# A change to a kernel

A Trainium2 kernel in Tile for eight cores. Each change is traced through the code before it is run; then its result is given, and at the end why.

## The reference

~~~python
import numpy as np
import jax
import jax.numpy as jnp
def _softmax(x, axis=-1):
    return jax.nn.softmax(x, axis=axis)
def _gelu(x):
    return jax.nn.gelu(x, approximate=True)
def _silu(x):
    return jax.nn.silu(x)
def _sigmoid(x):
    return jax.nn.sigmoid(x)
def _layernorm(x, axis=-1, eps=1e-5):
    m = jnp.mean(x, axis=axis, keepdims=True)
    v = jnp.var(x, axis=axis, keepdims=True)
    return (x - m) / jnp.sqrt(v + eps)
def _scatter_add(tgt, idx, src, axis=0):
    return tgt.at[idx].add(src)
def _segment_sum(src, seg, n):
    return jax.ops.segment_sum(src, seg, n)
kernel_name = 'mk_rec_standalone_d1_rec_0c4865'
def setup_float32(seed: int = 0):
    np.random.seed(seed)
    _w = jnp.asarray
    def _rec_inputs():
        import jax
        import jax.numpy as jnp
        _rk = jax.random.key(0)
        r_inputs = -0.000292821 + 1.00034 * jax.random.normal(jax.random.fold_in(_rk, 1), (4096, 32, 64), jnp.float32)
        return r_inputs
    r_inputs = _rec_inputs()
    def _L0_rec_setup():
        import jax, jax.numpy as jnp
        import numpy as np
        F = 32
        def _pair_indices(f):
            i_idx, j_idx = np.triu_indices(f, k=1)
            return (jnp.asarray(i_idx), jnp.asarray(j_idx))
        key = jax.random.key(0)
        k1, k2 = jax.random.split(key)
        B, D = (2048, 64)
        P = F * (F - 1) // 2
        inputs = jax.random.normal(k1, (B, F, D), dtype=jnp.float32)
        W = jax.random.normal(k2, (P, D, D), dtype=jnp.float32) * (1.0 / np.sqrt(D))
        return {'inputs': inputs, 'W': W}
    _L0_rec_all = _L0_rec_setup()
    _L0_rec_in = {k: v for k, v in _L0_rec_all.items() if k in ('W', )}
    del _L0_rec_all
    return {
        "r_inputs": r_inputs,
        "L0_rec_W": _L0_rec_in["W"],
    }
def reference_float32(r_inputs, L0_rec_W):
    import jax
    import jax.numpy as jnp
    def _L0_rec_ref(inputs, W):
        import jax, jax.numpy as jnp
        import numpy as np
        F = 32
        def _pair_indices(f):
            i_idx, j_idx = np.triu_indices(f, k=1)
            return (jnp.asarray(i_idx), jnp.asarray(j_idx))
        i_idx, j_idx = _pair_indices(F)
        vi = inputs[:, i_idx, :]
        vj = inputs[:, j_idx, :]
        vdotw = jnp.einsum('bpd,pde->bpe', vi, W)
        inter = vdotw * vj
        B = inputs.shape[0]
        return inter.reshape(B, -1)
    y = _L0_rec_ref(r_inputs, L0_rec_W)
    return y
def setup_inputs():
    return {k: jnp.asarray(v).astype(jnp.bfloat16) for k, v in setup_float32(0).items()}
def reference(**inputs):
    out = reference_float32(**{k: v.astype(jnp.float32) for k, v in inputs.items()})
    return jax.tree.map(lambda v: v.astype(jnp.bfloat16), out)
~~~

## The kernel

This version passes the check below.

~~~python
from concourse import bass, mybir, masks
from concourse.libnrt import ArmIdentity
from concourse.kernels.custom_comms.operand import get_peer_info
GROUPS = [list(range(8))]
F, D, B = 32, 64, 4096
NT = 4
P_PAIRS = F * (F - 1) // 2
NCH = 16
CU = P_PAIRS // NCH
CC = CU * D
HP = 16
CUTS = [0, 4, 10, 16, CU]
WCUTS = [0, 4, 16, CU]
HELPER = 1
FIRST = [(1,), (2, 4, 6), (3, 5, 7)]
X_ROUND = {9: 1, 19: 2, 35: 3}
def input_shard_spec():
    return {}
def off(i):
    return i * (2 * F - i - 1) // 2
def segments(p0, p1):
    res = []
    for i in range(F - 1):
        a, b = max(p0, off(i)), min(p1, off(i + 1))
        if a < b:
            res.append((i, a - off(i), b - off(i)))
    return res
def halves(p0, p1):
    for i, j0, j1 in segments(p0, p1):
        mid = p0 // CU * CU + HP - off(i)
        for a, b in ((j0, min(j1, mid)), (max(j0, mid), j1)):
            if a < b:
                yield i, a, b
def kernel(tc, ins, outs):
    nc = tc.nc
    bf = mybir.dt.bfloat16
    f32 = mybir.dt.float32
    POOL = mybir.EngineType.Pool
    x, w, out = ins["r_inputs"], ins["L0_rec_W"], outs[0]
    xf = x.rearrange("b f d -> b (f d)")
    phys = {a.logical: a.pa for a in (ArmIdentity(k, n=128) for k in range(128))}
    with (
        tc.tile_pool(name="const", bufs=1) as cpool,
        tc.tile_pool(name="xt", bufs=2) as xtpool,
        tc.tile_pool(name="stg", bufs=5) as spool,
        tc.tile_pool(name="ps", bufs=4, space=bass.MemoryType.PSUM) as ppool,
    ):
        ident = cpool.tile([128, 128], bf, name="ident")
        W = [cpool.tile([128, (HP if c else CU) * D], bf, name=f"W{c}") for c in range(NCH)]
        xts = [cpool.tile([128, F * D], bf, name=f"x{t}") for t in range(NT)]
        xh = cpool.tile([128, F * D], bf, name="xh")
        slots = cpool.tile([128, 7, 2, CC], bf, name="slots")
        shared = [slots[:]] + [W[c][:] for c in range(1, NCH)] + [xts[t][:] for t in range(1, NT)]
        def w_at(c, p):
            p -= c * CU
            return (0, p * D) if c == 0 or p < HP else (D, (p - CU + HP) * D)
        def load_w(c, p0, p1, cond=None):
            if c > 0 and p0 == c * CU + HP:
                h, b, p0 = D, 0, p1 - HP
            else:
                h, b = w_at(c, p0)
            kw = {} if cond is None else {"cond": cond}
            return nc.scalar.dma_start(
                out=W[c][h:h + D, b:b + (p1 - p0) * D].rearrange("d (p e) -> d p e", e=D),
                in_=w[p0:p1].rearrange("p d e -> d p e"), **kw)
        with tc.collective(replica_groups=GROUPS, shared_outs=shared, sems=27) as cc:
            arr = [[None] + list(cc.sems[0:7]), [None] + list(cc.sems[7:14])]
            credit, first = cc.sems[14:16], cc.sems[16:19]
            w_sem, x_sem, local = cc.sems[19:23], cc.sems[22:26], cc.sems[26]
            masks.make_identity(nc, ident[:])
            xcut = [0] + [(p + 1) * D for p in WCUTS[1:-1]] + [F * D]
            for arm in tc.SwitchCoreId([mybir.EngineType.SP], n=128):
                row = (arm.logical % 8) * NT * 128
                for a, b in zip(xcut, xcut[1:]):
                    nc.sync.dma_start(out=xts[0][:, a:b], in_=xf[row:row + 128, a:b])
            pid = nc.sync.partition_id()
            for a, b in zip(WCUTS, WCUTS[1:]):
                load_w(0, a, b)
            pid_a = nc.scalar.partition_id()
            load_w(1, CU, CU + HP, cond=(pid_a == 0))
            def transposes(t, xT, i0, i1, copy):
                res = None
                for g in range(i0, i1, 8):
                    n = min(8, i1 - g)
                    pt = ppool.tile([128, 1024], bf, name="pt", tag="ps")
                    for q in range(n):
                        i = g + q
                        nc.tensor.transpose(pt[:, q * 128:(q + 1) * 128],
                                            xts[t][:, i * D:(i + 2) * D], ident[:])
                    res = copy(xT[:, g * 128:(g + n) * 128], pt[:, 0:n * 128])
                return res
            def compute(t, c, p0, p1, xT, stg):
                last = None
                for i, j0, j1 in halves(p0, p1):
                    h, b = w_at(c, off(i) + j0)
                    m = i if h == 0 else i - 1
                    n = (j1 - j0) * D
                    ps = ppool.tile([128, HP * D], f32, name="ps", tag="ps")
                    for s in range(0, n, 512):
                        e = min(n, s + 512)
                        nc.tensor.matmul(ps[:, s:e], lhsT=xT[h:h + D, m * 128:(m + 1) * 128],
                                         rhs=W[c][h:h + D, b + s:b + e], start=True, stop=True)
                    o = (off(i) + j0 - c * CU) * D
                    xo = (i + 1 + j0) * D
                    last = nc.vector.tensor_mul(stg[:, o:o + n], ps[:, 0:n], xts[t][:, xo:xo + n])
                return last
            def send(peer, dst, src, sem):
                cc.remote_dma(dst, src, remote_sem=sem, pid=peer.peer_pid, routing_id=peer.peer_routing_id,
                              dma_engine_mask=peer.peer_dma_mask, local_sem=local)
                cc.wait_inc(local, peer.peer_dma_mask.bit_count(), acquire_for_writing=[src], block_collective=True)
            def core_arms():
                for arm in tc.SwitchCoreId([POOL], n=128):
                    r = arm.logical % 8
                    chip = arm.logical - r
                    peers = [get_peer_info(arm.pa, phys[chip + q]) for q in range(8)]
                    back = [get_peer_info(phys[chip + q], arm.pa).peer_dma_mask.bit_count() for q in range(8)]
                    yield r, peers, back
            def exchange(k, stg, a, b, r, peers, back):
                if r == 0:
                    for q in range(1, 8):
                        cc.wait_inc(arr[k % 2][q], back[q], acquire=[slots[:, q - 1, k % 2, a:b]])
                else:
                    send(peers[0], slots[:, r - 1, k % 2, a:b], stg[:, a:b], arr[k % 2][r])
            def first_exchange(stg, a, b, r, peers, back):
                if r == 0:
                    for s, qs in enumerate(FIRST):
                        cc.wait_inc(first[s], sum(back[q] for q in qs), acquire=[slots[:, q - 1, 0, a:b] for q in qs])
                else:
                    s = [r in qs for qs in FIRST].index(True)
                    send(peers[0], slots[:, r - 1, 0, a:b], stg[:, a:b], first[s])
            def aux_w(c, h, r, peers, back):
                a = W[c][h:128, :]
                if r == 0:
                    cc.wait_inc(w_sem[c % 4], back[HELPER], acquire=[a])
                elif r == HELPER:
                    send(peers[0], a, a, w_sem[c % 4])
            def aux_x(t, r, peers, back):
                if r == 0:
                    cc.wait_inc(x_sem[t], back[HELPER], acquire=[xts[t][:]])
                elif r == HELPER:
                    send(peers[0], xts[t][:], xh[:], x_sem[t])
            rows = out.rearrange("(r t p) c -> p r t c", r=8, p=128)
            def store(q0, q1, t, k, a, b, step=1, eng=nc.sync, p=pid):
                c = k % NCH * CC
                src = stgs[k][:, a:b] if q0 == 0 else slots[:, q0 - 1:q1 - 1:step, k % 2, a:b]
                dst = rows[:, 0, t, c + a:c + b] if q0 == 0 else rows[:, q0:q1:step, t, c + a:c + b]
                eng.dma_start(out=dst, in_=src, cond=(p == 0))
            stgs = {}
            lasts = {}
            def after(load, inst):
                tc.add_manual_dep(load.ins, inst.ins.name, mybir.DependencyInfo(
                    mybir.DependencyClass.Sync, mybir.DependencyReason.DATA), reason="order")
            def load_x(dst, src, cond):
                return [nc.scalar.dma_start(out=dst[:].rearrange("p (f g d) -> p g f d", g=2, d=D)[:, g],
                                            in_=src.rearrange("p (f g d) -> p g f d", g=2, d=D)[:, g], cond=cond)
                        for g in range(2)]
            def fetch(k):
                loads = []
                if k < NCH:
                    loads.append(load_w(k, k * CU, k * CU + HP, cond=(pid_a != 0)))
                    loads.append(load_w(k, k * CU + HP, (k + 1) * CU, cond=(pid_a != 0)))
                if k + 2 in X_ROUND:
                    t = X_ROUND[k + 2]
                    loads += load_x(xts[t], xf[bass.ds(pid_a * (NT * 128) + t * 128, 128), :], pid_a != 0)
                if k + 1 in X_ROUND:
                    t = X_ROUND[k + 1]
                    loads += load_x(xh, xf[t * 128:(t + 1) * 128, :], pid_a == HELPER)
                if loads and k - 2 in lasts:
                    after(loads[0], lasts[k - 2])
            xT = xtpool.tile([128, (F - 1) * 128], bf, name="xT")
            A, E = CUTS[1] * D, CC
            stgs[0] = spool.tile([128, CC], bf, name="stg")
            stgs[1] = spool.tile([128, CC], bf, name="stg")
            copied = transposes(0, xT, 0, 1, nc.vector.tensor_copy)
            after(load_w(1, CU, CU + HP, cond=(pid_a != 0)), copied)
            load_w(1, CU + HP, 2 * CU, cond=(pid_a != 0))
            compute(0, 0, CUTS[0], CUTS[1], xT, stgs[0])
            for r, peers, back in core_arms():
                first_exchange(stgs[0], 0, A, r, peers, back)
            compute(0, 0, CUTS[1], CUTS[2], xT, stgs[0])
            compute(0, 0, CUTS[2], CUTS[3], xT, stgs[0])
            transposes(0, xT, 1, 2, nc.vector.tensor_copy)
            lasts[0] = compute(0, 0, CUTS[3], CUTS[4], xT, stgs[0])
            store(1, 2, 0, 0, 0, A, 1, nc.scalar, pid_a)
            store(2, 8, 0, 0, 0, A, 2, nc.scalar, pid_a)
            store(3, 8, 0, 0, 0, A, 2, nc.scalar, pid_a)
            for r, peers, back in core_arms():
                exchange(0, stgs[0], A, E, r, peers, back)
                aux_w(1, D, r, peers, back)
            fetch(2)
            compute(0, 1, CU, CU + HP, xT, stgs[1])
            lasts[1] = compute(0, 1, CU + HP, 2 * CU, xT, stgs[1])
            for r, peers, back in core_arms():
                exchange(1, stgs[1], 0, E, r, peers, back)
                aux_w(2, 0, r, peers, back)
            transposes(0, xT, 2, F - 1, nc.scalar.copy)
            for a, b in zip(CUTS, CUTS[1:]):
                store(0, 1, 0, 0, a * D, b * D)
            store(1, 2, 0, 0, A, E)
            store(0, 1, 0, 1, 0, HP * D)
            store(2, 3, 0, 0, A, E)
            store(4, 5, 0, 0, A, E)
            store(1, 2, 0, 1, 0, E)
            for q in (5, 6, 3):
                store(q, q + 1, 0, 0, A, E)
            store(0, 1, 0, 1, HP * D, E)
            store(7, 8, 0, 0, A, E)
            for q in (4, 5, 2, 6, 3, 7):
                store(q, q + 1, 0, 1, 0, E)
            for k in range(2, NT * NCH):
                t, c = divmod(k, NCH)
                if c == 0:
                    xT = xtpool.tile([128, (F - 1) * 128], bf, name="xT")
                    transposes(t, xT, 0, F - 1, nc.scalar.copy)
                stgs[k] = spool.tile([128, CC], bf, name="stg")
                fetch(k + 1)
                lasts[k] = compute(t, c, c * CU, (c + 1) * CU, xT, stgs[k])
                for r, peers, back in core_arms():
                    if r == 0:
                        for q in range(1, 8):
                            m = peers[q].peer_dma_mask
                            cc.remote_sem_update(credit[k % 2], pid=peers[q].peer_pid, routing_id=peers[q].peer_routing_id,
                                                 dma_engine_mask=m & -m, release=[slots[:, q - 1, k % 2, :]], local_sem=local)
                        cc.wait_inc(local, 7, block_collective=True)
                    else:
                        cc.wait_inc(credit[k % 2], 1, block_collective=True)
                    exchange(k, stgs[k], 0, E, r, peers, back)
                    if k + 1 < NCH:
                        aux_w(k + 1, 0, r, peers, back)
                    if k in X_ROUND:
                        aux_x(X_ROUND[k], r, peers, back)
                for q in range(8):
                    store(q, q + 1, t, k, 0, E)
~~~

## The check

Each version is built for the chip and then run in the instruction-level simulator with its race detector on. The run must end, and the outputs must be finite and agree with the reference within bounds. A version can fail by a data race, a semaphore race, a deadlock, NaN or inf, wrong values, a read of memory that it has not written, or a refusal by the build. The simulator fills memory that was never written with NaN and refuses most reads of bytes that still belong to an earlier tile. Tile gives a tile its slot at its first write; tiles of one tag take their slots in the order in which the code first writes them, while other ready work may be reordered; a deadlock over slots is found when the kernel is built.

## Change 1, to the kernel above

~~~diff
--- before.py
+++ after.py
@@ -9,8 +9,9 @@
 CU = P_PAIRS // NCH
 CC = CU * D
 HP = 16
-CUTS = [0, 4, 10, 16, CU]
-WCUTS = [0, 4, 16, CU]
+CUTS = [0, 4, 8, 16, 24, CU]
+LOADS = [("x", 0, 5), ("w", 0, 8), ("x", 5, 17), ("w", 8, 16), ("w", 16, 24),
+         ("x", 17, 25), ("w", 24, CU), ("x", 25, F)]
 HELPER = 1
 FIRST = [(1,), (2, 4, 6), (3, 5, 7)]
 X_ROUND = {9: 1, 19: 2, 35: 3}
@@ -50,34 +51,32 @@
         xts = [cpool.tile([128, F * D], bf, name=f"x{t}") for t in range(NT)]
         xh = cpool.tile([128, F * D], bf, name="xh")
         slots = cpool.tile([128, 7, 2, CC], bf, name="slots")
-        shared = [slots[:]] + [W[c][:] for c in range(1, NCH)] + [xts[t][:] for t in range(1, NT)]
+        shared = [slots[:]] + [W[c][:] for c in range(2, NCH)] + [xts[t][:] for t in range(1, NT)]
         def w_at(c, p):
             p -= c * CU
             return (0, p * D) if c == 0 or p < HP else (D, (p - CU + HP) * D)
-        def load_w(c, p0, p1, cond=None):
+        def load_w(c, p0, p1, cond=None, eng=nc.scalar):
             if c > 0 and p0 == c * CU + HP:
                 h, b, p0 = D, 0, p1 - HP
             else:
                 h, b = w_at(c, p0)
             kw = {} if cond is None else {"cond": cond}
-            return nc.scalar.dma_start(
+            return eng.dma_start(
                 out=W[c][h:h + D, b:b + (p1 - p0) * D].rearrange("d (p e) -> d p e", e=D),
                 in_=w[p0:p1].rearrange("p d e -> d p e"), **kw)
-        with tc.collective(replica_groups=GROUPS, shared_outs=shared, sems=27) as cc:
+        with tc.collective(replica_groups=GROUPS, shared_outs=shared, sems=28) as cc:
             arr = [[None] + list(cc.sems[0:7]), [None] + list(cc.sems[7:14])]
-            credit, first = cc.sems[14:16], cc.sems[16:19]
-            w_sem, x_sem, local = cc.sems[19:23], cc.sems[22:26], cc.sems[26]
+            credit, first = cc.sems[14:16], cc.sems[16:20]
+            w_sem, x_sem, local = cc.sems[20:24], cc.sems[23:27], cc.sems[27]
             masks.make_identity(nc, ident[:])
-            xcut = [0] + [(p + 1) * D for p in WCUTS[1:-1]] + [F * D]
             for arm in tc.SwitchCoreId([mybir.EngineType.SP], n=128):
                 row = (arm.logical % 8) * NT * 128
-                for a, b in zip(xcut, xcut[1:]):
-                    nc.sync.dma_start(out=xts[0][:, a:b], in_=xf[row:row + 128, a:b])
-            pid = nc.sync.partition_id()
-            for a, b in zip(WCUTS, WCUTS[1:]):
-                load_w(0, a, b)
+                for kind, a, b in LOADS:
+                    if kind == "w":
+                        load_w(0, a, b, eng=nc.sync)
+                    else:
+                        nc.sync.dma_start(out=xts[0][:, a * D:b * D], in_=xf[row:row + 128, a * D:b * D])
             pid_a = nc.scalar.partition_id()
-            load_w(1, CU, CU + HP, cond=(pid_a == 0))
             def transposes(t, xT, i0, i1, copy):
                 res = None
                 for g in range(i0, i1, 8):
@@ -104,47 +103,56 @@
                     xo = (i + 1 + j0) * D
                     last = nc.vector.tensor_mul(stg[:, o:o + n], ps[:, 0:n], xts[t][:, xo:xo + n])
                 return last
-            def send(peer, dst, src, sem):
+            pending = [[] for _ in range(8)]
+            def send(r, peer, dst, src, sem):
                 cc.remote_dma(dst, src, remote_sem=sem, pid=peer.peer_pid, routing_id=peer.peer_routing_id,
                               dma_engine_mask=peer.peer_dma_mask, local_sem=local)
-                cc.wait_inc(local, peer.peer_dma_mask.bit_count(), acquire_for_writing=[src], block_collective=True)
+                pending[r].append((peer.peer_dma_mask.bit_count(), src))
+            def settle(r):
+                if pending[r]:
+                    cc.wait_inc(local, sum(n for n, _ in pending[r]), block_collective=True,
+                                acquire_for_writing=[src for _, src in pending[r] if src is not None])
+                    pending[r].clear()
             def core_arms():
+                before = [list(p) for p in pending]
                 for arm in tc.SwitchCoreId([POOL], n=128):
                     r = arm.logical % 8
+                    pending[r] = list(before[r])
                     chip = arm.logical - r
                     peers = [get_peer_info(arm.pa, phys[chip + q]) for q in range(8)]
                     back = [get_peer_info(phys[chip + q], arm.pa).peer_dma_mask.bit_count() for q in range(8)]
+                    settle(r)
                     yield r, peers, back
             def exchange(k, stg, a, b, r, peers, back):
                 if r == 0:
                     for q in range(1, 8):
                         cc.wait_inc(arr[k % 2][q], back[q], acquire=[slots[:, q - 1, k % 2, a:b]])
                 else:
-                    send(peers[0], slots[:, r - 1, k % 2, a:b], stg[:, a:b], arr[k % 2][r])
+                    send(r, peers[0], slots[:, r - 1, k % 2, a:b], stg[:, a:b], arr[k % 2][r])
             def first_exchange(stg, a, b, r, peers, back):
                 if r == 0:
                     for s, qs in enumerate(FIRST):
                         cc.wait_inc(first[s], sum(back[q] for q in qs), acquire=[slots[:, q - 1, 0, a:b] for q in qs])
                 else:
                     s = [r in qs for qs in FIRST].index(True)
-                    send(peers[0], slots[:, r - 1, 0, a:b], stg[:, a:b], first[s])
+                    send(r, peers[0], slots[:, r - 1, 0, a:b], stg[:, a:b], first[s])
             def aux_w(c, h, r, peers, back):
                 a = W[c][h:128, :]
                 if r == 0:
                     cc.wait_inc(w_sem[c % 4], back[HELPER], acquire=[a])
                 elif r == HELPER:
-                    send(peers[0], a, a, w_sem[c % 4])
+                    send(r, peers[0], a, a, w_sem[c % 4])
             def aux_x(t, r, peers, back):
                 if r == 0:
                     cc.wait_inc(x_sem[t], back[HELPER], acquire=[xts[t][:]])
                 elif r == HELPER:
-                    send(peers[0], xts[t][:], xh[:], x_sem[t])
+                    send(r, peers[0], xts[t][:], xh[:], x_sem[t])
             rows = out.rearrange("(r t p) c -> p r t c", r=8, p=128)
-            def store(q0, q1, t, k, a, b, step=1, eng=nc.sync, p=pid):
+            def store(q0, q1, t, k, a, b, step=1, eng=nc.sync, p=None):
                 c = k % NCH * CC
                 src = stgs[k][:, a:b] if q0 == 0 else slots[:, q0 - 1:q1 - 1:step, k % 2, a:b]
                 dst = rows[:, 0, t, c + a:c + b] if q0 == 0 else rows[:, q0:q1:step, t, c + a:c + b]
-                eng.dma_start(out=dst, in_=src, cond=(p == 0))
+                eng.dma_start(out=dst, in_=src, cond=((pid if p is None else p) == 0))
             stgs = {}
             lasts = {}
             def after(load, inst):
@@ -168,25 +176,39 @@
                 if loads and k - 2 in lasts:
                     after(loads[0], lasts[k - 2])
             xT = xtpool.tile([128, (F - 1) * 128], bf, name="xT")
-            A, E = CUTS[1] * D, CC
+            A, M, E = CUTS[1] * D, CUTS[3] * D, CC
             stgs[0] = spool.tile([128, CC], bf, name="stg")
             stgs[1] = spool.tile([128, CC], bf, name="stg")
             copied = transposes(0, xT, 0, 1, nc.vector.tensor_copy)
-            after(load_w(1, CU, CU + HP, cond=(pid_a != 0)), copied)
-            load_w(1, CU + HP, 2 * CU, cond=(pid_a != 0))
+            after(load_w(1, CU, CU + HP), copied)
             compute(0, 0, CUTS[0], CUTS[1], xT, stgs[0])
             for r, peers, back in core_arms():
                 first_exchange(stgs[0], 0, A, r, peers, back)
             compute(0, 0, CUTS[1], CUTS[2], xT, stgs[0])
-            compute(0, 0, CUTS[2], CUTS[3], xT, stgs[0])
+            half = compute(0, 0, CUTS[2], CUTS[3], xT, stgs[0])
+            after(load_w(1, CU + HP, 2 * CU), half)
+            for r, peers, back in core_arms():
+                if r == 0:
+                    cc.wait_inc(first[3], back[1], acquire=[slots[:, 0, 0, A:M]])
+                elif r == 1:
+                    send(r, peers[0], slots[:, 0, 0, A:M], stgs[0][:, A:M], first[3])
+            compute(0, 0, CUTS[3], CUTS[4], xT, stgs[0])
+            lasts[0] = compute(0, 0, CUTS[4], CUTS[5], xT, stgs[0])
             transposes(0, xT, 1, 2, nc.vector.tensor_copy)
-            lasts[0] = compute(0, 0, CUTS[3], CUTS[4], xT, stgs[0])
+            for arm in tc.SwitchCoreId([mybir.EngineType.SP], n=128):
+                if arm.logical % 8 == 0:
+                    for a, b in zip(CUTS, CUTS[1:]):
+                        nc.sync.dma_start(out=rows[:, 0, 0, a * D:b * D], in_=stgs[0][:, a * D:b * D])
             store(1, 2, 0, 0, 0, A, 1, nc.scalar, pid_a)
             store(2, 8, 0, 0, 0, A, 2, nc.scalar, pid_a)
             store(3, 8, 0, 0, 0, A, 2, nc.scalar, pid_a)
             for r, peers, back in core_arms():
-                exchange(0, stgs[0], A, E, r, peers, back)
-                aux_w(1, D, r, peers, back)
+                if r == 0:
+                    for q in range(1, 8):
+                        cc.wait_inc(arr[0][q], back[q], acquire=[slots[:, q - 1, 0, (M if q == 1 else A):E]])
+                else:
+                    a = M if r == 1 else A
+                    send(r, peers[0], slots[:, r - 1, 0, a:E], stgs[0][:, a:E], arr[0][r])
             fetch(2)
             compute(0, 1, CU, CU + HP, xT, stgs[1])
             lasts[1] = compute(0, 1, CU + HP, 2 * CU, xT, stgs[1])
@@ -194,17 +216,16 @@
                 exchange(1, stgs[1], 0, E, r, peers, back)
                 aux_w(2, 0, r, peers, back)
             transposes(0, xT, 2, F - 1, nc.scalar.copy)
-            for a, b in zip(CUTS, CUTS[1:]):
-                store(0, 1, 0, 0, a * D, b * D)
-            store(1, 2, 0, 0, A, E)
+            pid = nc.sync.partition_id()
+            store(1, 2, 0, 0, A, M, 1, nc.scalar, pid_a)
+            store(1, 2, 0, 0, M, E)
             store(0, 1, 0, 1, 0, HP * D)
+            store(0, 1, 0, 1, HP * D, E)
             store(2, 3, 0, 0, A, E)
             store(4, 5, 0, 0, A, E)
             store(1, 2, 0, 1, 0, E)
-            for q in (5, 6, 3):
+            for q in (5, 6, 3, 7):
                 store(q, q + 1, 0, 0, A, E)
-            store(0, 1, 0, 1, HP * D, E)
-            store(7, 8, 0, 0, A, E)
             for q in (4, 5, 2, 6, 3, 7):
                 store(q, q + 1, 0, 1, 0, E)
             for k in range(2, NT * NCH):
@@ -221,7 +242,7 @@
                             m = peers[q].peer_dma_mask
                             cc.remote_sem_update(credit[k % 2], pid=peers[q].peer_pid, routing_id=peers[q].peer_routing_id,
                                                  dma_engine_mask=m & -m, release=[slots[:, q - 1, k % 2, :]], local_sem=local)
-                        cc.wait_inc(local, 7, block_collective=True)
+                        pending[0].append((7, None))
                     else:
                         cc.wait_inc(credit[k % 2], 1, block_collective=True)
                     exchange(k, stgs[k], 0, E, r, peers, back)
~~~

### Trace

1. The hunks in order.
 - `CUTS` becomes [0,4,8,16,24,31]. `LOADS` replaces `WCUTS`.
 - `shared` drops W[1]. `load_w` takes `eng`.
 - `sems` goes from 27 to 28, and `first` has four entries.
 - Start loads of W0 move onto SP inside the switch, beside those of x0. The conditional early load of W[1] goes.
 - `send` queues its local count in `pending`, and `settle` waits at the next `core_arms`.
 - `store` takes `p=None`, with `pid` read late.
 - W[1] is loaded by every core. Core 1 gets an extra exchange of columns A:M. Core 0 stores stgs[0] inside an SP switch. `aux_w(1, ...)` goes.
 - Later stores are reordered. Credit updates append `(7, None)`.

2. Semaphore indices. `arr` uses 0 to 13, `credit` 14 and 15, `first` 16 to 19, `w_sem` 20 to 23, `x_sem` 23 to 26 and `local` 27. Entry 23 is both w_sem[3] and x_sem[0]. X_ROUND holds only t = 1, 2, 3, so x_sem[0] is never used and x uses 24, 25, 26. The highest index, 27, fits `sems=28`.

3. Coverage of the start loads. The x pieces are 0-5, 5-17, 17-25, 25-32 and the W pieces are 0-8, 8-16, 16-24, 24-31. All 32 fields and 31 pairs are written once. The first transpose reads `xts[0][:, 0:128]`, which the first x piece covers. Pairs 0-3 read fields 1 to 4, also in it. Pairs 24-30 read fields 25 to 31, the last piece. Tile orders these reads after the DMAs.

4. W[1]. Does any core read it unwritten? `load_w(1, CU, CU + HP)` fills partitions 0:64 with pairs 31-46. `load_w(1, CU + HP, 2 * CU)` sets h=64, b=0 and p0=46, and so fills 16 pairs, 46-61. `w_at` maps local pair 16 to column (16-31+16)*64 = 64, which matches pair 47 at index 1. Both loads are unconditional and precede `compute(0, 1, ...)` in program order. No remote write to W[1] remains, so leaving it out of `shared` is consistent. The added dependencies come from `copied` and `half`, both earlier DVE work that does not need W[1], so no cycle arises.

5. `pid` moved. Is it used before it is bound? The early stores pass `pid_a`, and `(pid if p is None else p)` then never touches `pid`. The first store without `p` is `store(1, 2, 0, 0, M, E)`, after `pid = nc.sync.partition_id()`. The switch that stores stgs[0] uses `arm.logical % 8 == 0` and needs neither register. Its arms for other cores are empty; no printed line rules on that.

6. Slot columns of round 0, with A=256, M=1024, E=1984. Core 1 sends 0:A to first[0], A:M to first[3] and M:E to arr[0][1]. Core 0 waits `back[1]` on first[3], acquires A:M, and later acquires M:E for q=1 and A:E for the rest. Stores for q=1 are 0:A, A:M and M:E, each after its acquire. For q=2 to 7, 0:A comes from the two strided stores and A:E from the single stores for 2, 4, 5, 6, 3, 7. For k=1, q=0 is stored in two pieces and 1, 4, 5, 2, 6, 3, 7 once each. The output is complete.

7. PSUM and slots. `ps` is [128, 1024] f32, 4 KiB or two banks. Four slots fill eight banks, as before. The new pieces are 4, 4, 8, 8 and 7 pairs, at most 512 columns each. The moved `transposes(0, xT, 1, 2, ...)` still precedes chunk 1. The DVE consumes the tiles in that same order, so no slot cycle forms. `stg` keeps five slots.

8. Deferred waits. Can a source be overwritten before its send has been read? On core 1, `stgs[0][:, 0:A]` is sent, then compute writes columns from A upward. The wait falls in the next `core_arms`. In the main loop the send of stgs[k] is settled at k+1, while the slot is rewritten by stgs[k+5]. `xh` sent at k=9 is settled at k=10 and reloaded by `fetch(18)`, called at k=17. W[c] is not rewritten on the helper. Each closes at `settle(r)`, which carries `acquire_for_writing`.

9. Can the shared `local` be met by the wrong increment? At k=9 core 1 has three sends in flight: data, W[10] and x1. `settle` waits for the sum of all three, and nothing else is issued on `local` before it. Partial counts cannot pass the wait. Core 0 has only the seven credit updates per round and waits for 7 at the next round.

10. Python state across arms. `before` is copied when the generator starts, and `pending[r] = list(before[r])` restores it for every chip, so 16 arms with one r do not accumulate. The counts kept are those of the last chip, applied to all chips. That is sound if mask widths agree between chips, and the lines of `get_peer_info` are left out.

11. Remote semaphore reuse. arr[0][r] takes round 0 and then round 2. The round 2 send waits for credit[0], which core 0 issues after the round 0 wait. w_sem[c % 4] is reused after four rounds, with credits between. For data, W and x sends in flight together the remote semaphores differ. first[3] is used once.

12. Deadlock. Core 0 waits first[0..2], then first[3], then arr[0]. Core 1 sends in that same order, and its `settle` depends only on DMA completion. Core 0 waits for W[2] after arr[1], and the helper sends arr[1] and then W[2]. No loop closes.

13. The end. At k=63 each sender appends its last send and core 0 appends 7. No `core_arms` follows, so these are never settled. What is at risk? The source stgs[63] is not rewritten, and core 0's `arr` wait covers arrival of the data. Only increments of `local` stay unawaited at the exit of `tc.collective`. Whether that exit drains, clears or checks semaphores is in lines left out, and the Trainium skill does not say. If it clears them with no order, a semaphore race would follow.

14. Weighing. All data paths close on printed lines. The riskiest new access is a source read whose wait is deferred, closed by `settle(r)` at the next `core_arms`. The unsettled final `local` increments are the one open place, and no printed line turns them into a failure. The forecast is a pass with real doubt, and a semaphore race is the likeliest alternative.

Verdict before the run: it passes the check (chance of passing: 60 in 100).

### Result

The version failed with a semaphore race.

~~~text
concourse.bass_interp.WorkerRaceCondition: Worker process crashed during simulation: 3 (exit code 1), 4 (exit code 1)
Worker 3 raised bass_rust.SemaphoreRace: DVE (I-118668) waits for semaphore $128 collective_27_88 >= 480, which can be met by Pool (I-9920) (incremented it to 480) and also by Pool (I-9920) (incremented it to 480), Pool (I-56300) (incremented it to 496), Pool (I-57318) (incremented it to 528): on hardware the wait may pass after either.
(The other workers' errors are in this exception's `raised`, and on stderr.)
~~~

## Trying a fix

Worker 3 reports its DVE waiting for 480 on `collective_27_88`, likely `local`, since 27 is its index. Arms announce unequal totals there, and each join pads the smaller ones. With 16 counts per send, the largest totals are 48 after k=1, 32 more in each of rounds 2 to 14 and 16 more in round 10 for x1: 480 at round 14. Core 2 settles send 13 to reach 464, issues send 14, and only then does the join pad 16. Nothing orders that pad against send 14, so either can complete the 480 that guards reuse of `stgs[13]` by `stgs[18]`. The deferred `settle(r)` before new sends in one arm set this off. One cure is that each join that pads follows completed sends and precedes new ones; a separate settling switch keeps the deferral. The last sends need one too.

~~~diff
--- before.py
+++ after.py
@@ -113,14 +113,18 @@
                     cc.wait_inc(local, sum(n for n, _ in pending[r]), block_collective=True,
                                 acquire_for_writing=[src for _, src in pending[r] if src is not None])
-                    pending[r].clear()
+            def settle_all():
+                if any(pending):
+                    for arm in tc.SwitchCoreId([POOL], n=128):
+                        settle(arm.logical % 8)
+                    for p in pending:
+                        p.clear()
             def core_arms():
-                before = [list(p) for p in pending]
+                settle_all()
                 for arm in tc.SwitchCoreId([POOL], n=128):
                     r = arm.logical % 8
-                    pending[r] = list(before[r])
+                    pending[r].clear()
                     chip = arm.logical - r
                     peers = [get_peer_info(arm.pa, phys[chip + q]) for q in range(8)]
                     back = [get_peer_info(phys[chip + q], arm.pa).peer_dma_mask.bit_count() for q in range(8)]
-                    settle(r)
                     yield r, peers, back
             def exchange(k, stg, a, b, r, peers, back):
@@ -253,2 +257,3 @@
                 for q in range(8):
                     store(q, q + 1, t, k, 0, E)
+            settle_all()
~~~

Every core now waits for all its outstanding `local` increments before the settling join pads, and sends again only in the next switch, which announces nothing on `local`. Both padding and counted sends therefore precede new increments. The final call also announces round 63. The risks are the additional switches, arms that are empty on core 0 early on, and another race hidden behind this one, perhaps in the early exchange. The original already relied on padding after completed sends, which favours a pass. Chance of passing: 77 in 100.

The patched version passed the check.

The pass bears out the padding race on `local` and cures it: each join on `local` now pads with nothing in flight there. It keeps the change's deferral and adds one settling switch before each exchange after the first, and one at the end. The 16 counts per send are likely, since `get_peer_info` is not printed. The final `settle_all()` was not tested alone, and the patched version was not run on a chip.

## Why change 1 failed

An increment that a wait did not count, but that could complete its value in place of one that it counted, is safe only when it is ordered after the wait or after the increments that the wait counted. Before the change `send` announced its count and held Pool in the same arm, so the join padded a semaphore on which nothing was in flight, and the next send came after the padding. That order protected every later DVE write waiting on `local`.

On a chip no harm is shown by the message or the printed code; only the checker objects.

The trace in hindsight. Step 9 asked the right question but closed it too widely. For core 1 at k=9 its sum holds, since that arm announces the largest total. For core 0 "only the seven credit updates per round" leaves out the padding that the join adds while those seven are in flight, and the other senders are not examined. The step also considered only Pool's blocking wait, although `acquire_for_writing` makes DVE's later writes wait on `local` too.

The printed `settle(r)` before `yield`, followed by an unsettled `send` in the same arm, showed increments crossing joins. `(7, None)` beside mask counts and the helper's sum showed unequal totals on one semaphore.

Step 8 closed slot reuse at `settle(r)` without asking which increments could satisfy that count on DVE. Step 10 compared mask widths between chips only, as a condition, and did not compare totals across the cores' arms.

Step 13 suspected the unsettled last sends. That is a different place from the DVE wait in the message, so step 14 was wrong to call it "the one open place". At the end of the kernel only announced counts are waited for, and these were not announced; the patched version announces them in its final `settle_all()`.

To carry over. When a wait on a shared local semaphore is deferred past the end of a Switch arm, check every engine that inherits it through `acquire_for_writing`, and compare the totals the arms announce while sends are still in flight.
